# Gated cross-attention and three-layer feed-forward block over 256-token chunks

A Trainium2 kernel in raw Bass, and a series of changes to it. Each change is traced through the code, then its result is given.

The kernel takes the tokens in chunks of 256, two tiles of 128 rows (`TT` is 2), with `D` 512, so `KT` and `G` are 4 and `U` is 8. For the first chunk PE, ACT, the DVE and Pool follow the list `FIRST`: PE transposes and multiplies into eight PSUM banks, and ACT and the DVE split each tile transposed by a `T1`, `CT` or `T2` item into a high and a low float16 half in `xT` or `hT`. The kinds `T1`, `CT` and `T2` are these cuts: PE counts them on `first_turned`, ACT on `first_hi`, the DVE on `first_lo`. Before PE reuses a bank in `FIRST`, `user_before` finds the previous user and `released` gives the semaphore and count that free it. After `FIRST`, a loop over `SLOTS` runs the feed-forward layers and weaves in the attention of the following chunk.

## The inputs

The reference program's inputs, by name, type and shape:

~~~text
x: float32 [2, 2048, 512]
ctx_1024: float32 [2, 128, 512]
g_xattn: float32 [1]
g_ffn: float32 [1]
L0_xattn_Wq: float32 [512, 512]
L0_xattn_Wk: float32 [512, 512]
L0_xattn_Wv: float32 [512, 512]
L0_xattn_Wo: float32 [512, 512]
L0_xattn_bq: float32 [512]
L0_xattn_bk: float32 [512]
L0_xattn_bv: float32 [512]
L0_xattn_bo: float32 [512]
L0_ffn_k0: bool [1024, 2048]
L0_ffn_k1: bool [2048, 2048]
L0_ffn_k2: bool [2048, 512]
L0_ffn_s0: float32 []
L0_ffn_s1: float32 []
L0_ffn_s2: float32 []
~~~

## The kernel

This version passes the check below. Parts that the changes do not touch are left out, as marked.

~~~python
from contextlib import ExitStack
import concourse.bass as bass
from concourse import mybir
P = 128
def gated_block_kernel(nc: bass.Bass, x, ctx, g_xattn, g_ffn, Wq, Wk, Wv, Wo, bq, bk, bv, bo,
                       k0, k1, k2, s0, s1, s2, out):
    f32, f16, f8 = mybir.dt.float32, mybir.dt.float16, mybir.dt.float8e5
    u8, u32 = mybir.dt.uint8, mybir.dt.uint32
    ALU = mybir.AluOpType
    ACT = mybir.ActivationFunctionType
    AX = mybir.AxisListType
    TOKENS, D = x.shape
    KEYS_ALL = ctx.shape[0]
    BATCHES = KEYS_ALL // P
    F = k1.shape[0]
    HEAD = 32
    HEADS = D // HEAD
    KT = D // P
    FT = F // P
    G = HEADS // 4
    CHUNK = 256
    TT = CHUNK // P
    CHUNKS = TOKENS // CHUNK
    PER_BATCH = CHUNKS // BATCHES
    U = G * TT
    VW = 2 * HEAD + 2
    EPS = 1e-5
    XS = 64.0
    HS = 32.0
    W0S = 2.0
    WS = 256.0
    VS = 16.0
    PS = 1024.0
    W1S = 2.0 ** -11
    OUTS = 4.0 / (HS / 2 * W1S)
    SCALE = HEAD ** -0.5
    PAIRS = FT // 2
    GROUPS = PAIRS // 2
    HALF = CHUNK // 2
    QW = 2 * P
    A_L11, A_L12, A_S4, A_L22, A_S1, A_S2, A_S3 = range(7)
    B_R11, B_R22, B_R21, B_T1, B_T3, B_T2, B_T4 = range(7)
    A, B, C = range(3)
    STEPS = [(A_L11, B_R11, A, True), (A_L12, B_R21, B, True), (A_S2, B_T2, A, False),
# ... lines 45 to 47 left out
    PLAIN = [(0, (0, 1)), (0, (2, 3)), (0, (4, 5)), (0, (6, 7)), (1, (0, 1, 2)), (1, (3, 4, 5)), (1, (6, 7))]
    PLAIN_ENDS = (3, 6)
    SLOTS = [("L0", i, 0) for i in range(PAIRS)] + [("L2P", GROUPS - 1, h) for h in range(2)]
# ... lines 51 to 54 left out
    WEAVE = {}
    def weave(slot, kind, n, ahead=1):
        WEAVE.setdefault(slot, []).append((ahead, (kind, n)))
# ... lines 58 to 72 left out
    for woven_in, later in ((QUERIES, 0), (QUERIES_0, 3)):
        for g in range(G):
            woven_in.setdefault(1 + 2 * g + later, []).extend([(1, ("Q", g)), (1, ("QS", g))])
        for g, slot in enumerate((3 + later, 5 + later, 13, 17)):
            woven_in.setdefault(slot, []).append((1, ("QL", g)))
    QUERIES_0[0] = [(1, (kind, t)) for kind in ("N1", "T1") for t in range(TT)]
    LOOP_ITEMS = [item for where in (QUERIES, WEAVE) for slot in sorted(where) for _, item in where[slot]]
    def woven(s, f):
        items = (QUERIES if f else QUERIES_0).get(s, []) + WEAVE.get(s, [])
        if f == CHUNKS - 2:
            items = [(ahead, item) for ahead, item in items if ahead == 1 and item[0] != "LOAD"]
        return items
    def first(*items):
        return [(0, (kind, n)) for kind, n in items]
    FIRST = first(("LN", 0), ("LN", 1), ("N1", 0), ("N1", 1), ("WARM", 14), ("T1", 0), ("T1", 1), ("CQ", 0), ("CQ", 1),
                  ("CQ", 2), ("CQ", 3), ("CX", 0), ("CX", 1), ("WARM", 6), ("SCALARS", 0), ("Q", 0), ("Q", 1),
                  ("QP", 0), ("QD", 0), ("K", 0), ("KP", 0), ("QP", 1), ("KM", 0), ("K", 1), ("KP", 1), ("KM", 1),
                  ("QD", 1), ("Q", 2), ("K", 2), ("S", 0))
    EARLY = {0: first(("QP", 2), ("KP", 2), ("KM", 2), ("QD", 2)),
             1: first(("QP", 3), ("KP", 3), ("KM", 3), ("QD", 3)), 2: first(("VP", 0)),
             5: first(("KP", 4)), 6: first(("KP", 5)), 7: first(("KP", 6)), 8: first(("KP", 7))}
    MIDDLE = {0: first(("Q", 3), ("K", 3), ("V", 0)), 1: first(("V", 1), ("CO", 0)), 2: first(("CO", 1), ("CL", 0)),
              3: first(("CO", 2), ("CL", 1), ("BO", 0)), 4: first(("K", 4), ("CO", 3), ("CL", 2), ("XB", 0)),
              5: first(("K", 5), ("CL", 3), ("XB", 1)), 6: first(("K", 6)), 7: first(("K", 7), ("WO", 0)),
              8: first(("N2", 0), ("W0", 0)), 9: first(("T2", 0))}
    for k in range(U + 2):
        FIRST += EARLY.get(k, [])
        FIRST += first(*((kind, k + ahead) for kind, ahead in (("S", 1), ("EX", 0)) if 0 <= k + ahead < U))
        FIRST += first(("PV", k - 2)) if k > 2 else []
        FIRST += MIDDLE.get(k, [])
        FIRST += first(("PT", k - 1)) if 0 <= k - 1 < U else []
        FIRST += first(("PV", 0)) if k == 2 else []
        FIRST += first(("CT", 0)) if k == 5 else []
    FIRST += first(("CT", 1), ("W0", 1), ("V", 2), ("WO", 1), ("L0T", 0), ("L0T", 1), ("V", 3)) + [(1, ("LN", 0))]
    FIRST += first(("N2", 1)) + [(1, ("LN", 1))] + first(("T2", 1), ("L0T", 2))
    FIRST_ITEMS = [item for a, item in FIRST if a == 0]
    FIRST_FFN = {1: ("W0", 2), 3: ("W0", 3), 5: ("VP", 1)}
    LATE_WEIGHTS = ({6: (0, 0), 11: (1, 0), 13: (0, 1), 16: (0, 2), 18: (2, 0), 20: (0, 3), 22: (1, 1), 24: (0, 4),
                     26: (1, 2), 28: (3, 0), 30: (1, 3), 32: (1, 4), 34: (2, 1), 36: (2, 2), 38: (2, 3), 40: (3, 1)},
                    {11: (2, 4), 25: (3, 2), 29: (3, 3), 33: (3, 4)})
    def unit(n, a):
        return divmod(n, TT) if a else (n % G, n // G)
    ON_PE = ("Q", "S", "PV", "WO")
    LOOP_BANK = {item: 5 + n % 3 for n, item in enumerate(i for i in LOOP_ITEMS if i[0] in ON_PE)}
    KIND_BANKS = {"CX": (4, 5), "V": (4, 4), "S": (0, 1), "PT": (2, 3), "PV": (4, 5), "T1": (2, 3), "CT": (2, 3), "WO": (0, 7)}
    FIRST_BANK = {item: KIND_BANKS[item[0]][item[1] % 2] for item in FIRST_ITEMS if item[0] in KIND_BANKS}
    FIRST_BANK.update((item, 6 + n % 2)
                      for n, item in enumerate(i for i in FIRST_ITEMS if i[0] in ("Q", "K", "T2")))
    FIRST_BANK.update((item, item[1]) for item in FIRST_ITEMS if item[0] == "L0T")
    def user_before(items, bank, item):
        before = [i for i in items[:items.index(item)] if bank.get(i) == bank[item]]
        return before[-1] if before else None
    es = ExitStack()
    with es:
        def sb(name, shape, dt):
            return es.enter_context(nc.sbuf_tensor(name, shape, dt))
        def sem(name):
            return es.enter_context(nc.semaphore(name))
        def pair_of(name):
            return [sem(name + "0"), sem(name + "1")]
        W0 = sb("W0", [P, KT, F], f8)
        W1 = sb("W1", [P, GROUPS, 7, PAIRS, QW], f8)
        W2 = sb("W2", [P, FT, D], f8)
        Wq_hi, Wq_lo = sb("Wq_hi", [P, KT, D], f16), sb("Wq_lo", [P, KT, D], f16)
        Wo_hi, Wo_lo = sb("Wo_hi", [P, KT, D], f16), sb("Wo_lo", [P, KT, D], f16)
        Kst = sb("Kst", [P, HEADS, BATCHES, P], f16)
        V = sb("V", [P, BATCHES, HEADS, VW], f16)
# ... lines 140 to 144 left out
        Y = sb("Y", [P, TT, D], f32)
        X = sb("X", [P, TT, D], f32)
        R = sb("R", [P, TT, D], f32)
# ... lines 148 to 156 left out
        PT = sb("PT", [P, 2, 8, P], f16)
# ... lines 158 to 186 left out
        KHL = F_flat[:, 0:KT * BATCHES * P].bitcast(f16).rearrange("p (a k n) -> p a k n", a=2, k=KT)
# ... lines 188 to 190 left out
        banks = [es.enter_context(nc.psum_tensor(f"bank{n}", [P, 512], f32)) for n in range(8)]
        q_dram = nc.dram_tensor("q_bounce", (G, 2, HEAD, 4, CHUNK), f16, kind="Internal").ap()
        k_dram = nc.dram_tensor("k_bounce", (2, HEAD, KT, 4, BATCHES * P), f16, kind="Internal").ap()
# ... lines 194 to 211 left out
        wo_step, wo_mv, wo_var, wo_rstd, n2_ready = (sem(n) for n in (
            "wo_step", "wo_mv", "wo_var", "wo_rstd", "n2_ready"))
        first_turned, first_hi, first_lo = sem("first_turned"), sem("first_hi"), sem("first_lo")
        xs_hi, xs_lo, crossed = sem("xs_hi"), sem("xs_lo"), pair_of("crossed")
        q_done, q_split, q_lo = sem("q_done"), sem("q_split"), sem("q_lo")
# ... lines 217 to 221 left out
        wo_done, xb_ready, x1_ready = sem("wo_done"), sem("xb_ready"), sem("x1_ready")
        l0_done, l0_relu, l0_step, l0_t, l0_hi, l0_lo = (sem(n) for n in (
            "l0_done", "l0_relu", "l0_step", "l0_t", "l0_hi", "l0_lo"))
        l1_done, l1_copy, l1_sum, h1_hi, h1_lo = (sem(n) for n in (
            "l1_done", "l1_copy", "l1_sum", "h1_hi", "h1_lo"))
        l2_done, l2_last, out_ready = sem("l2_done"), sem("l2_last"), sem("out_ready")
        NU, NT, NG, NX = U, TT, G, 3 * TT
        NP, NL1, NC, NH, NL2 = PAIRS, 7 * GROUPS, 3 * GROUPS, 4 * GROUPS, 2 * GROUPS
        CUT = {"T1": 0, "CT": TT, "T2": 2 * TT}
        FIRST_CUT = {item: n + 1 for n, item in enumerate(i for i in FIRST_ITEMS if i[0] in CUT)}
        def nth(chunk, per_chunk, n):
            return chunk * per_chunk + (n + 1)
        def nth_sent(chunk, per_chunk, n, each=16):
            return ((chunk - 1) * (per_chunk // 2) + (n // 2 + 1)) * each
        tanh_x, tanh_f, _, fin_part, sgn0, _, h_scale, _, _, fin, wo_scale, abs0, abs1 = (
            c[:, n:n + 1] for n in range(13))
        def query_home(n, a):
            return Qhl_later[:, n - 2] if a == 0 and n >= 2 else Qhl[:, n % 2]
        def wait_apart(engine, semaphore, value):
            engine.wait_ge(semaphore, value)
            engine.nop(nofuse=True)
        def mask_keys(engine, n, hl, semaphore):
            engine.tensor_tensor(
                Kb[:, hl, n, :].rearrange("p (j k) -> p j k", j=4),
                KHL[:, hl, n, 0:P].rearrange("p (o k) -> p o k", o=1).to_broadcast([P, 4, P]),
                own_head[:, :].rearrange("p (j o) -> p j o", o=1).to_broadcast([P, 4, P]),
                ALU.mult).then_inc(semaphore, 1)
# ... lines 249 to 252 left out
        def by_rows(w):
            return w.rearrange("(k p) n -> p k n", p=P)
        def to_all(v, n):
            return v.rearrange("(a n) -> a n", a=1).to_broadcast([P, n])
        k1_rows = k1.rearrange("(k p) (a q n) -> q a p k n", p=P, a=2, q=GROUPS)
        def load_k1(engine, q):
            for a in range(2):
                engine.dma_start(
                    W1[:, q, 2 * a:2 * a + 2].rearrange("p b i n -> p (b i) n").bitcast(u32),
                    k1_rows[q, a]).then_inc(k1_in[q], 16)
        @block.sync
        def _(sp):
            def load(to, source, semaphore):
                sp.dma_start(to, source).then_inc(semaphore, 16)
# ... lines 267 to 290 left out
            def attend(item, a):
                kind, n = item
                if kind in CUT:
# ... lines 294 to 299 left out
                    if kind == "T2":
                        wait_apart(sp, l0_done, nth(a - 1, NP, NP - 1))
                    dst = hT if kind == "T2" else xT
                    sp.dma_start_transpose(dst[:, :, n * P:(n + 1) * P],
# ... lines 304 to 330 left out
            def keep_x1(a):
                sp.wait_ge(x1_ready, nth(a, NT, NT - 1))
                sp.dma_start(R_flat, X_flat).then_inc(r_copied, 16)
            def store(f):
                sp.wait_ge(out_ready, nth(f, NT, NT - 1))
                sp.dma_start(out_v[f], R_flat).then_inc(out_stored, 16)
# ... lines 337 to 368 left out
            def prepare(item):
                kind, n = item
                if kind == "KP":
                    b, m = divmod(n, KT)
                    pool.wait_ge(k_hi, n + 1)
                    pool.tensor_tensor(KHL[:, 1, m, b * P:(b + 1) * P], Kf[n], KHL[:, 0, m, b * P:(b + 1) * P],
                                       ALU.subtract).then_inc(k_lo, 1)
                if kind == "KM" and n:
                    pool.wait_ge(head_made, 4)
                    mask_keys(pool, n, 0, k_masked_hi)
            def add_bias(a, t):
                pool.tensor_tensor(X[:, t, :], Y[:, t, :], bo_b[:, :], ALU.add).then_inc(xb_ready, 1)
# ... lines 381 to 419 left out
        def _(act):
            def load(to, source, semaphore):
                act.dma_start(to, source).then_inc(semaphore, 16)
# ... lines 423 to 449 left out
            def exponents(n, a, bank):
                act.wait_ge(s_max, nth(a, NU, n))
                if a == 0 and n >= 2:
                    act.wait_ge(p_turned, n - 1)
                if a:
                    act.wait_ge(p_lo, nth(a, NU, n - 2))
                for j in range(4):
                    last = nc.scalar.activation(
                        Pf[:, n % 2, j * P:(j + 1) * P], bank[:, j * P:(j + 1) * P], ACT.Exp,
                        bias=nmax[:, n % 2, j:j + 1], scale=1.0)
                last.then_inc(p_ready, 1)
            def query_parts(n, a, bank):
                act.wait_ge(q_done, nth(a, NG, n))
# ... lines 463 to 468 left out
                if a == 1 and n < 2:
                    act.wait_ge(s_done, nth(0, NU, TT * (n + 2) + TT - 1))
                nc.scalar.activation(query_home(n, a)[:, 0, :], bank[:, 0:CHUNK], ACT.Identity,
                                     bias=bq_c[:, n:n + 1], scale=1 / (XS * WS))
                if a or n:
                    act.wait_ge(q_lo, nth(a, NG, n - 1))
                nc.scalar.activation(Qf[:, :], bank[:, 0:CHUNK], ACT.Identity, bias=bq_c[:, n:n + 1],
                                     scale=1 / (XS * WS)).then_inc(q_split, 1)
            def attend_first(item):
                kind, n = item
                bank = banks[FIRST_BANK[item]] if item in FIRST_BANK else None
                if kind in CUT:
                    act.wait_ge(first_turned, FIRST_CUT[item])
                    if kind == "CT":
                        act.wait_ge(q_done, NG)
                    if kind == "T2":
                        act.wait_ge(const_step, 3)
                    to, scale = (hT, h_scale) if kind == "T2" else (xT, XS if kind == "T1" else 1.0)
                    nc.scalar.activation(to[:, 0:KT, n * P:(n + 1) * P], bank.rearrange("p (k n) -> p k n", k=KT),
                                         ACT.Copy, scale=scale).then_inc(first_hi, 1)
                if kind == "QP":
                    query_parts(n, 0, banks[FIRST_BANK["Q", n]])
                if kind == "EX":
                    exponents(n, 0, banks[FIRST_BANK["S", n]])
                if kind == "PT":
                    act.wait_ge(p_turned, n + 1)
                    if n >= 2:
                        act.wait_ge(pv_done, n - 1)
                    nc.scalar.activation(PT[:, n % 2, 0:4, :], bank.rearrange("p (j n) -> p j n", j=4),
                                         ACT.Copy, scale=PS).then_inc(p_hi, 1)
            def attend(item, a):
# ... lines 500 to 531 left out
            def pair_hi(i, f):
                if f == 0:
                    act.wait_ge(l0_relu, nth(0, NP, i))
                    nc.scalar.activation(H0[:, 0, i, 0:4, :], Fp[:, i % 3, 0:4, :], ACT.Copy).then_inc(l0_hi, 1)
                    return
                act.wait_ge(l0_t, nth(f - 1, NP, i))
                if i == 0:
                    act.wait_ge(l1_done, nth(f - 1, NL1, NL1 - 1))
                nc.scalar.activation(H0[:, 0, i], Fp[:, i % 3, 1:8, :], ACT.Copy).then_inc(l0_hi, 1)
            def take(q, s, f, to, bank):
                act.wait_ge(l1_done, nth(f, NL1, 7 * q + s))
                nc.scalar.activation(to[:, :, :], banks[bank][:, 0:CHUNK].rearrange("p (j n) -> p j n", j=2),
                                     ACT.Copy).then_inc(l1_copy, 1)
            def h1_part(q, half, late, hl):
                return h1[:, q % 2, hl, 2 * half:2 * half + 2, late * HALF:(late + 1) * HALF]
            def plain_half(q, half):
                act.wait_ge(l1_done, nth(0, NL1, 7 * q + PLAIN_ENDS[half]))
                if q >= 2 and half == 0:
                    act.wait_ge(l2_done, 2 * (q - 2) + 2)
                nc.scalar.activation(h1[:, q % 2, 0, 2 * half:2 * half + 2, :],
                                     banks[half][:, :].rearrange("p (j n) -> p j n", j=2), ACT.Relu)\
                    .then_inc(h1_hi, 2)
            def feed(slot, f):
                kind, n, s = slot
                if kind == "L0":
                    if f == 0 and n == 0:
                        act.wait_ge(k_kept, 32)
                    act.wait_ge(l0_done, nth(f, NP, n))
                    if n >= 3:
                        act.wait_ge(l0_lo, nth(f, NP, n - 3))
# ... lines 562 to 617 left out
        def _(dve):
            V_ = nc.vector
# ... lines 620 to 633 left out
            def words(w):
                return w.bitcast(u32)
            def follow_sign():
                sign_bits = w1_mask[:, :]
                V_.tensor_scalar(sign_bits, scal[:, 3:4].bitcast(u32), 31, 7, ALU.logical_shift_right,
                                 ALU.logical_shift_left).then_inc(const_step, 1)
                for n, shift in enumerate((8, 16)):
                    dve.wait_ge(const_step, 5 + n)
                    V_.scalar_tensor_tensor(out=sign_bits, in0=sign_bits, scalar=shift, in1=sign_bits,
                                            op0=ALU.logical_shift_left, op1=ALU.bitwise_or)\
                        .then_inc(const_step, 1)
                dve.wait_ge(const_step, 7)
                dve.wait_ge(masks_made, 2)
                V_.tensor_tensor(sign_bits, sign_bits, eleventh_mask[:, :], ALU.bitwise_xor)\
                    .then_inc(const_step, 1)
                dve.wait_ge(const_step, 8)
            def attend_first(item):
                kind, n = item
                bank = banks[FIRST_BANK[item]] if item in FIRST_BANK else None
                if kind in CUT:
                    dve.wait_ge(first_hi, FIRST_CUT[item])
                    to, scale = (hT, h_scale) if kind == "T2" else (xT, XS if kind == "T1" else 1.0)
                    V_.scalar_tensor_tensor(
                        out=to[:, KT:2 * KT, n * P:(n + 1) * P], in0=bank.rearrange("p (k n) -> p k n", k=KT),
                        scalar=scale, in1=to[:, 0:KT, n * P:(n + 1) * P], op0=ALU.mult, op1=ALU.subtract)\
                        .then_inc(first_lo, 1)
                if kind == "PT":
                    dve.wait_ge(p_hi, n + 1)
                    V_.scalar_tensor_tensor(
                        out=PT[:, n % 2, 4:8, :], in0=bank.rearrange("p (j n) -> p j n", j=4), scalar=PS,
                        in1=PT[:, n % 2, 0:4, :], op0=ALU.mult, op1=ALU.subtract).then_inc(p_lo, 1)
                if kind == "PV":
                    g, t = unit(n, 0)
                    v = bank.rearrange("p (j n) -> p j n", j=4)
# ... lines 668 to 678 left out
            def attend(item, a):
# ... lines 680 to 683 left out
                if kind == "LN":
# ... lines 685 to 687 left out
                    if n == TT - 1:
                        wait_apart(dve, ln_step, nth(a, NT, TT - 1))
                        for t in range(TT):
                            last = V_.bn_aggr(mv[:, t, :], stats[:, t, :])
                        last.then_inc(ln_mv, 1)
                if kind == "N1":
                    if n == 0:
# ... lines 695 to 711 left out
                if kind == "S":
                    dve.wait_ge(s_done, nth(a, NU, n))
                    V_.tensor_reduce(nmax[:, n % 2, :], bank[:, :].rearrange("p (j k) -> p j k", j=4),
                                     AX.X, ALU.max, negate=True).then_inc(s_max, 1)
                if kind == "PS":
                    dve.wait_ge(p_hi, nth(a, NU, n))
# ... lines 718 to 744 left out
            def pair_lo(i, f):
                dve.wait_ge(l0_hi, nth(f, NP, i))
                rows, of = (slice(0, 4), slice(0, 4)) if f == 0 else (slice(0, 7), slice(1, 8))
                V_.tensor_tensor(H0[:, 1, i, rows, :], Fp[:, i % 3, of, :], H0[:, 0, i, rows, :], ALU.subtract)\
                    .then_inc(l0_lo, 1)
            def add(q, s, f, to, bank):
                dve.wait_ge(l1_done, nth(f, NL1, 7 * q + s))
                V_.tensor_tensor(to[:, :, :], banks[bank][:, 0:CHUNK].rearrange("p (j n) -> p j n", j=2),
                                 to[:, :, :], ALU.add).then_inc(l1_sum, 1)
            def h1_part(q, half, late, hl):
                return h1[:, q % 2, hl, 2 * half:2 * half + 2, late * HALF:(late + 1) * HALF]
            def h1_rest(q, n, f, half, late, source):
                dve.wait_ge(h1_hi, nth(f, NH, 4 * q + n))
                V_.scalar_tensor_tensor(out=h1_part(q, half, late, 1), in0=source, scalar=0.0,
                                        in1=h1_part(q, half, late, 0), op0=ALU.max, op1=ALU.subtract)\
                    .then_inc(h1_lo, 1)
            def plain_rest(q, half):
                dve.wait_ge(h1_hi, 4 * q + 2 * half + 2)
                V_.scalar_tensor_tensor(out=h1[:, q % 2, 1, 2 * half:2 * half + 2, :],
                                        in0=banks[half][:, :].rearrange("p (j n) -> p j n", j=2), scalar=0.0,
                                        in1=h1[:, q % 2, 0, 2 * half:2 * half + 2, :], op0=ALU.max,
                                        op1=ALU.subtract).then_inc(h1_lo, 2)
# ... lines 767 to 804 left out
            def finish(f):
                dve.wait_ge(r_copied, nth(f, 16, 15))
                for t in range(TT):
                    dve.wait_ge(l2_last, nth(f, NT, t))
                    V_.scalar_tensor_tensor(out=R[:, t, :], in0=banks[3 + t][:, :], scalar=fin,
                                            in1=R[:, t, :], op0=ALU.mult, op1=ALU.add)\
                        .then_inc(out_ready, 1)
            def prepare(item):
# ... lines 813 to 826 left out
                if kind == "VP":
                    if n == 0:
                        dve.wait_ge(bv_in, 16)
                    dve.wait_ge(v_done, 2 * n + 2)
                    V_.tensor_tensor(Vf, banks[FIRST_BANK["V", 2 * n]][:, :], bv_b, ALU.add).then_inc(v_float, 1)
                    dve.wait_ge(v_hi, n + 1)
                    V_.scalar_tensor_tensor(
# ... lines 834 to 859 left out
                if kind == "W0":
                    if n == 0:
                        dve.wait_ge(k0_in, 32)
                    for half in range(2):
# ... lines 864 to 871 left out
                        V_.scalar_tensor_tensor(out=a, in0=b, scalar=7, in1=a, op0=ALU.logical_shift_left,
                                                op1=ALU.bitwise_or).then_inc(w0_made, 1)
            def weight_step(q, step):
                Wg, made = W1[:, q], w1_made[q]
# ... lines 876 to 881 left out
                if step == 1:
                    dve.wait_ge(w1_signs, q + 1)
                    V_.tensor_tensor(Wg[:, A_S3], L11, L21, ALU.subtract, saturate=False).then_inc(made, 1)
                if step == 2:
                    V_.scalar_tensor_tensor(out=Wg[:, A_S1], in0=L21, scalar=-1.0, in1=L22, op0=ALU.mult,
                                            op1=ALU.subtract, saturate=False).then_inc(made, 1)
                if step == 3:
                    dve.wait_ge(made, 1)
                    V_.tensor_tensor(Wg[:, A_S2], L22, Wg[:, A_S3], ALU.subtract, saturate=False).then_inc(made, 1)
                if step == 4:
                    dve.wait_ge(made, 3)
                    dve.wait_ge(l1_done, nth(0, NL1, 7 * q + 6))
                    V_.tensor_tensor(Wg[:, A_S4], L12, Wg[:, A_S2], ALU.subtract, saturate=False).then_inc(made, 1)
            def last_weights():
                dve.wait_ge(k2_in, 16)
                dve.wait_ge(masks_made, 2)
                w2 = words(W2[:, :, :].rearrange("p k n -> p (k n)"))
                V_.tensor_scalar(w2, w2, 7, ones_mask[:, :], ALU.logical_shift_left, ALU.bitwise_xor)\
                    .then_inc(w2_made, 1)
            V_.memset(PT[:, 1], 0.0).then_inc(zeros_made, 1)
            V_.memset(own_head[:, :], 0.0).then_inc(head_zero, 1)
            dve.wait_ge(head_zero, 1)
# ... lines 904 to 910 left out
            for f in range(CHUNKS):
                for s, slot in enumerate(SLOTS):
                    if f == 0 and s in FIRST_FFN:
                        prepare(FIRST_FFN[s])
                    feed(slot, f)
                    if f < 2 and s in LATE_WEIGHTS[f]:
# ... lines 917 to 922 left out
                        for ahead, item in woven(s, f):
                            attend(item, f + ahead)
            finish(CHUNKS - 1)
        @block.tensor
        def _(pe):
            mm, turn = nc.tensor.matmul, nc.tensor.transpose
            def released(item, a):
                kind, n = item
                if kind in CUT:
                    return first_lo, FIRST_CUT[item]
                return {"CX": (ctx_taken, n + 1), "K": (k_float, n + 1), "V": (v_float, n // 2 + 1), "PT": (p_lo, n + 1),
                        "Q": (q_split, nth(a, NG, n)), "S": (p_ready, nth(a, NU, n)),
                        "PV": (pv_scaled, nth(a, NU, n)), "WO": (x1_ready, nth(a, NT, n))}[kind]
            def turn_four(bank, of, semaphore):
                for k in range(4):
                    last = turn(bank[:, k * P:(k + 1) * P], of(k), ident[:, :])
                last.then_inc(semaphore, 1)
            def begin(item):
                kind, n = item
                if kind == "WARM":
                    pe.wait_ge(zeros_made, 1)
                    idle = PT[:, 1].rearrange("p a n -> p (a n)")
                    for _ in range(n):
                        mm(banks[1][:, :], idle[:, 0:P], idle[:, 0:4 * P], start=True, stop=True)
                if item not in FIRST_BANK:
                    return
                bank = banks[FIRST_BANK[item]]
                before = user_before(FIRST_ITEMS, FIRST_BANK, item)
                if before is not None and not (kind == "V" and n % 2):
                    pe.wait_ge(*released(before, 0))
                if kind == "CX":
                    if n == 0:
                        pe.wait_ge(ident_made, 1)
                        pe.wait_ge(ctx_in, 16)
                    turn_four(bank, lambda k: ctx_f[:, n, k * P:(k + 1) * P], ctx_turned)
                if kind == "K":
# ... lines 959 to 962 left out
                    for k in range(KT):
                        last = mm(bank[:, 0:P], Wk_f[:, k, m * P:(m + 1) * P], ctxT[:, k, b * P:(b + 1) * P],
                                  start=k == 0, stop=k == KT - 1)
                    last.then_inc(k_done, 1)
                if kind == "V":
                    if n == 0:
# ... lines 969 to 971 left out
                    for k in range(KT):
                        last = mm(bank[:, columns], ctxT[:, k, b * P:(b + 1) * P], Wv_f[:, k, columns],
                                  start=k == 0, stop=k == KT - 1, skip_group_check=True)
                    last.then_inc(v_done, 1)
                if kind == "T1":
                    pe.wait_ge(n1_ready, n + 1)
                    turn_four(bank, lambda k: xn[:, n, k * P:(k + 1) * P], first_turned)
                if kind == "CT":
                    pe.wait_ge(attn_ready, G * (n + 1))
                    turn_four(bank, lambda k: attn[:, n, k * P:(k + 1) * P], first_turned)
                if kind == "T2":
                    pe.wait_ge(n2_ready, n + 1)
                    turn_four(bank, lambda k: xn[:, n, k * P:(k + 1) * P], first_turned)
                if kind == "PT":
                    pe.wait_ge(p_ready, n + 1)
                    turn_four(bank, lambda j: Pf[:, n % 2, j * P:(j + 1) * P], p_turned)
                if kind == "Q":
                    if n == 0:
                        pe.wait_ge(wq_lo, KT)
                        pe.wait_ge(first_lo, FIRST_CUT["T1", TT - 1])
                    queries(n, bank)
                if kind == "S":
                    g, t = unit(n, 0)
                    pe.wait_ge(q_lo, g + 1)
                    pe.wait_ge(k_masked, g + 2)
                    if g > 0:
                        pe.wait_ge(k_masked_hi, g)
                    for i, (hl_q, hl_k) in enumerate(((0, 0), (1, 0), (0, 1), (1, 1))):
                        last = mm(bank[:, :], query_home(g, 0)[:, hl_q, t * P:(t + 1) * P], Kb[:, hl_k, g, :],
                                  start=i == 0, stop=i == 3)
                    last.then_inc(s_done, 1)
                if kind == "PV":
                    if n == 0:
                        pe.wait_ge(v_lo, 1)
                    pe.wait_ge(p_lo, n + 1)
                    weighted(n, bank, 0)
                if kind == "L0T":
                    pe.wait_ge(w0_made, n + 2)
                    pe.wait_ge(first_lo, FIRST_CUT["T2", 0])
                    layer_one(n, 0, P)
                if kind == "WO":
                    if n == 0:
                        pe.wait_ge(wo_lo, KT)
                    pe.wait_ge(first_lo, FIRST_CUT["CT", n])
                    projected(n, bank)
            def layer_one(n, begin, end):
                for half in range(2):
                    o = banks[n % 3][:, half * CHUNK + begin:half * CHUNK + end]
                    tile = n + half * PAIRS
                    for k in range(KT):
                        w = W0[:, k, tile * P:(tile + 1) * P]
                        mm(o, w, hT[:, k, begin:end], start=k == 0, stop=False)
                        last = mm(o, w, hT[:, KT + k, begin:end], start=False, stop=k == KT - 1)
                return last
            def queries(n, bank):
                for k in range(KT):
                    w_h, w_l = (w[:, k, n * P:(n + 1) * P] for w in (Wq_hi, Wq_lo))
                    mm(bank[:, 0:CHUNK], w_h, xT[:, k, :], start=k == 0, stop=False)
                    mm(bank[:, 0:CHUNK], w_h, xT[:, KT + k, :], start=False, stop=False)
                    last = mm(bank[:, 0:CHUNK], w_l, xT[:, k, :], start=False, stop=k == KT - 1)
                last.then_inc(q_done, 1)
            def weighted(n, bank, a):
                batch = a // PER_BATCH
                g, t = unit(n, a)
                for j in range(4):
                    o, v = bank[:, j * P:j * P + VW - 1], V[:, batch, 4 * g + j, 0:VW - 1]
                    mm(o, PT[:, n % 2, j, :], v, start=True, stop=False)
                    last = mm(o, PT[:, n % 2, 4 + j, :], v, start=False, stop=True)
                last.then_inc(pv_done, 1)
            def projected(n, bank):
                for k in range(KT):
                    c_h, c_l = (xT[:, KT * hl + k, n * P:(n + 1) * P] for hl in range(2))
                    mm(bank[:, :], c_h, Wo_hi[:, k, :], start=k == 0, stop=False)
                    mm(bank[:, :], c_h, Wo_lo[:, k, :], start=False, stop=False)
                    last = mm(bank[:, :], c_l, Wo_hi[:, k, :], start=False, stop=k == KT - 1)
                last.then_inc(wo_done, 1)
            def attend(item, a):
                kind, n = item
# ... lines 1050 to 1063 left out
                if kind == "S":
# ... lines 1065 to 1069 left out
                    for j in range(4):
                        last = mm(bank[:, j * P:(j + 1) * P], Qst[:, g % 2, j, t * P:(t + 1) * P],
                                  Kst[:, 4 * g + j, batch, :], start=True, stop=True)
                    last.then_inc(s_done, 1)
                if kind == "PV":
                    pe.wait_ge(p_crossed[n % 2], nth_sent(a, NU, n))
# ... lines 1076 to 1079 left out
            def plain_product(q, s):
                half, pairs = PLAIN[s]
                if s == 0:
                    pe.wait_ge(w1_signs, q + 1)
                if s in (0, 4) and q == 0:
                    pe.wait_ge(l0_relu, NP - 1 + half)
                if s in (0, 4) and q > 0:
                    pe.wait_ge(h1_lo, 4 * (q - 1) + 2 * half + 2)
                for i in pairs:
                    if q == 0:
                        pe.wait_ge(l0_lo, i + 1)
                    for j in range(2):
                        o = banks[half][:, j * CHUNK:(j + 1) * CHUNK]
                        for b in range(2):
                            w = W1[:, q, 2 * half + b, i, j * P:(j + 1) * P]
                            mm(o, w, H0[:, 0, i, 2 * b:2 * b + 2, :], start=i == j == b == 0, stop=False,
                               skip_group_check=True)
                            last = mm(o, w, H0[:, 1, i, 2 * b:2 * b + 2, :], start=False,
                                      stop=i == PAIRS - 1 and b == 1, skip_group_check=True)
                last.then_inc(l1_done, 1)
            def feed(slot, f):
                kind, n, s = slot
                if kind == "L0":
                    if f == 0 and n % 2 == 0:
                        pe.wait_ge(w0_made, n + 2)
                    if n == 0 and f == 0:
                        pe.wait_ge(first_lo, NX)
                    if n == 0 and f:
                        for t in range(TT):
                            pe.wait_ge(crossed[t % 2], nth_sent(f, NX, 2 * TT + t))
                    if n >= 3:
                        pe.wait_ge(l0_relu, nth(f, NP, n - 3))
                    if n < 2 and f == 1:
                        pe.wait_ge(h1_lo, nth(0, NH, NH - 1))
                    if n < 2 and f >= 2:
                        pe.wait_ge(h1_lo, nth(f - 1, NH, NH - 2))
                    if n == 2 and f >= 2:
                        pe.wait_ge(l1_sum, nth(f - 2, NC, NC - 1))
                    begun = f == 0 and ("L0T", n) in FIRST_BANK
                    layer_one(n, P if begun else 0, CHUNK).then_inc(l0_done, 1)
                if kind == "L1" and f == 0:
                    plain_product(n, s)
                    return
                if kind == "L1":
                    a_of, b_of, bank, opens = STEPS[s]
                    if f == 1 and s == P1:
                        pe.wait_ge(w1_made[n], 4)
                    if s == P1 and n == 0:
                        pe.wait_ge(l0_relu, nth(f, NP, NP - 2))
# ... lines 1129 to 1142 left out
                    for i in range(PAIRS):
                        if s == P1 and n == 0:
                            pe.wait_ge(l0_lo, nth(f, NP, i))
                        for j in range(2):
# ... lines 1147 to 1150 left out
                            last = mm(o, w, H0[:, 1, i, b_of, :], start=False, stop=i == PAIRS - 1,
                                      skip_group_check=True)
                    last.then_inc(l1_done, 1)
            def second_feed(q, h, f, once=False):
                if h == 0:
                    wait_apart(pe, h1_lo, nth(f, NH, 4 * q + 3))
# ... lines 1157 to 1161 left out
                for t in range(TT):
# ... lines 1163 to 1168 left out
                    if q == GROUPS - 1 and h == 1:
                        last.then_inc(l2_last, 1)
                if not (q == GROUPS - 1 and h == 1):
                    last.then_inc(l2_done, 1)
                else:
                    pe.nop(nofuse=True).then_inc(l2_done, 1)
            for a, item in FIRST:
                if a == 0:
# ... lines 1177 to 1190 left out
_INS = ["x", "ctx_1024", "g_xattn", "g_ffn", "L0_xattn_Wq", "L0_xattn_Wk", "L0_xattn_Wv", "L0_xattn_Wo",
        "L0_xattn_bq", "L0_xattn_bk", "L0_xattn_bv", "L0_xattn_bo", "L0_ffn_k0", "L0_ffn_k1",
        "L0_ffn_k2", "L0_ffn_s0", "L0_ffn_s1", "L0_ffn_s2"]
def kernel(**inputs):
# ... lines 1195 to 1200 left out
    for name in _INS:
# ... lines 1202 to 1209 left out
        args.append(nc.dram_tensor(f"in_{name}_dram", a.shape, _mybir.dt.from_np(a.dtype),
                                   kind="ExternalInput").ap())
    shape = inputs["x"].shape
    out = nc.dram_tensor("out_dram", (shape[0] * shape[1], shape[2]), _mybir.dt.float32,
# ... lines 1214 to 1218 left out
~~~

## The check

Each version is built for the chip and then run in the instruction-level simulator with its race detector on. The run must end, and the outputs must be finite and agree with the reference within bounds. A version can fail by a data race (a PSUM bank conflict among them), a semaphore race, a deadlock, NaN or inf, wrong values, a read of memory that it has not written, or a refusal by the build. The simulator fills memory that was never written with NaN and refuses most reads of bytes that still belong to an earlier tile.

## Change 1, to the kernel above

~~~diff
--- before.py
+++ after.py
@@ -94,7 +94,7 @@
     MIDDLE = {0: first(("Q", 3), ("K", 3), ("V", 0)), 1: first(("V", 1), ("CO", 0)), 2: first(("CO", 1), ("CL", 0)),
               3: first(("CO", 2), ("CL", 1), ("BO", 0)), 4: first(("K", 4), ("CO", 3), ("CL", 2), ("XB", 0)),
               5: first(("K", 5), ("CL", 3), ("XB", 1)), 6: first(("K", 6)), 7: first(("K", 7), ("WO", 0)),
-              8: first(("N2", 0), ("W0", 0)), 9: first(("T2", 0))}
+              8: first(("N2", 0)), 9: first(("T2", 0))}
     for k in range(U + 2):
         FIRST += EARLY.get(k, [])
         FIRST += first(*((kind, k + ahead) for kind, ahead in (("S", 1), ("EX", 0)) if 0 <= k + ahead < U))
@@ -103,10 +103,10 @@
         FIRST += first(("PT", k - 1)) if 0 <= k - 1 < U else []
         FIRST += first(("PV", 0)) if k == 2 else []
         FIRST += first(("CT", 0)) if k == 5 else []
-    FIRST += first(("CT", 1), ("W0", 1), ("V", 2), ("WO", 1), ("L0T", 0), ("L0T", 1), ("V", 3)) + [(1, ("LN", 0))]
-    FIRST += first(("N2", 1)) + [(1, ("LN", 1))] + first(("T2", 1), ("L0T", 2))
+    FIRST += first(("CT", 1), ("W0", 0), ("WO", 1)) + [(1, ("LN", 0))] + first(("V", 2), ("V", 3), ("N2", 1))
+    FIRST += [(1, ("LN", 1))] + first(("T2", 1))
     FIRST_ITEMS = [item for a, item in FIRST if a == 0]
-    FIRST_FFN = {1: ("W0", 2), 3: ("W0", 3), 5: ("VP", 1)}
+    FIRST_FFN = {0: ("W0", 1), 1: ("W0", 2), 3: ("W0", 3), 5: ("VP", 1)}
     LATE_WEIGHTS = ({6: (0, 0), 11: (1, 0), 13: (0, 1), 16: (0, 2), 18: (2, 0), 20: (0, 3), 22: (1, 1), 24: (0, 4),
                      26: (1, 2), 28: (3, 0), 30: (1, 3), 32: (1, 4), 34: (2, 1), 36: (2, 2), 38: (2, 3), 40: (3, 1)},
                     {11: (2, 4), 25: (3, 2), 29: (3, 3), 33: (3, 4)})
@@ -114,11 +114,10 @@
         return divmod(n, TT) if a else (n % G, n // G)
     ON_PE = ("Q", "S", "PV", "WO")
     LOOP_BANK = {item: 5 + n % 3 for n, item in enumerate(i for i in LOOP_ITEMS if i[0] in ON_PE)}
-    KIND_BANKS = {"CX": (4, 5), "V": (4, 4), "S": (0, 1), "PT": (2, 3), "PV": (4, 5), "T1": (2, 3), "CT": (2, 3), "WO": (0, 7)}
+    KIND_BANKS = {"CX": (4, 5), "V": (4, 4), "S": (0, 1), "PT": (2, 3), "PV": (4, 5), "T1": (2, 3), "CT": (2, 3), "WO": (0, 1)}
     FIRST_BANK = {item: KIND_BANKS[item[0]][item[1] % 2] for item in FIRST_ITEMS if item[0] in KIND_BANKS}
     FIRST_BANK.update((item, 6 + n % 2)
                       for n, item in enumerate(i for i in FIRST_ITEMS if i[0] in ("Q", "K", "T2")))
-    FIRST_BANK.update((item, item[1]) for item in FIRST_ITEMS if item[0] == "L0T")
     def user_before(items, bank, item):
         before = [i for i in items[:items.index(item)] if bank.get(i) == bank[item]]
         return before[-1] if before else None
@@ -929,7 +928,7 @@
             def released(item, a):
                 kind, n = item
                 if kind in CUT:
-                    return first_lo, FIRST_CUT[item]
+                    return first_lo, CUT[kind] + n + 1
                 return {"CX": (ctx_taken, n + 1), "K": (k_float, n + 1), "V": (v_float, n // 2 + 1), "PT": (p_lo, n + 1),
                         "Q": (q_split, nth(a, NG, n)), "S": (p_ready, nth(a, NU, n)),
                         "PV": (pv_scaled, nth(a, NU, n)), "WO": (x1_ready, nth(a, NT, n))}[kind]
@@ -1005,24 +1004,11 @@
                         pe.wait_ge(v_lo, 1)
                     pe.wait_ge(p_lo, n + 1)
                     weighted(n, bank, 0)
-                if kind == "L0T":
-                    pe.wait_ge(w0_made, n + 2)
-                    pe.wait_ge(first_lo, FIRST_CUT["T2", 0])
-                    layer_one(n, 0, P)
                 if kind == "WO":
                     if n == 0:
                         pe.wait_ge(wo_lo, KT)
                     pe.wait_ge(first_lo, FIRST_CUT["CT", n])
                     projected(n, bank)
-            def layer_one(n, begin, end):
-                for half in range(2):
-                    o = banks[n % 3][:, half * CHUNK + begin:half * CHUNK + end]
-                    tile = n + half * PAIRS
-                    for k in range(KT):
-                        w = W0[:, k, tile * P:(tile + 1) * P]
-                        mm(o, w, hT[:, k, begin:end], start=k == 0, stop=False)
-                        last = mm(o, w, hT[:, KT + k, begin:end], start=False, stop=k == KT - 1)
-                return last
             def queries(n, bank):
                 for k in range(KT):
                     w_h, w_l = (w[:, k, n * P:(n + 1) * P] for w in (Wq_hi, Wq_lo))
@@ -1115,8 +1101,14 @@
                         pe.wait_ge(h1_lo, nth(f - 1, NH, NH - 2))
                     if n == 2 and f >= 2:
                         pe.wait_ge(l1_sum, nth(f - 2, NC, NC - 1))
-                    begun = f == 0 and ("L0T", n) in FIRST_BANK
-                    layer_one(n, P if begun else 0, CHUNK).then_inc(l0_done, 1)
+                    for half in range(2):
+                        o = banks[n % 3][:, half * CHUNK:(half + 1) * CHUNK]
+                        for k in range(KT):
+                            tile = n + half * PAIRS
+                            w = W0[:, k, tile * P:(tile + 1) * P]
+                            mm(o, w, hT[:, k, :], start=k == 0, stop=False)
+                            last = mm(o, w, hT[:, KT + k, :], start=False, stop=k == KT - 1)
+                    last.then_inc(l0_done, 1)
                 if kind == "L1" and f == 0:
                     plain_product(n, s)
                     return
~~~

The change drops the `L0T` items and `layer_one`, reorders `W0`, `V`, `WO` and `N2`, moves the second `WO` to bank 1, and makes `released` count cuts by `CUT`. Two things are to be checked: whether every bank reuse guarded by `released` still follows the DVE's read of that bank, and whether `banks[0]` and `banks[1]` are drained of `WO` results before the first `L0` matmuls.

The DVE raises `first_lo` once per cut in the order of `FIRST`: `("T1", 0)`, `("T1", 1)`, `("CT", 0)`, `("T2", 0)`, `("CT", 1)`, `("T2", 1)`. `user_before` returns a cut for three users only: `("PT", 0)` follows `("T1", 0)`, `("PT", 1)` follows `("T1", 1)`, `("PT", 6)` follows `("CT", 0)`. `CUT[kind] + n + 1` gives 1, 2 and 3, their places in that order. `("WO", 1)` follows `("S", 7)` in bank 1 and awaits `p_ready` 8; `("V", 2)` follows `("PV", 6)` in bank 4 and awaits `pv_scaled` 7. Each guarded reuse follows the read.

`WO` fills banks 0 and 1, and `L0` opens with `pe.wait_ge(first_lo, NX)`, where `NX` is 6. The sixth increment is the DVE's subtraction for `("T2", 1)`, which awaits ACT's sixth `first_hi`. The Trainium skill's page "PSUM — Partial Sum Buffer" lets only ACT and the DVE read PSUM and calls both queues strict FIFO. Both `WO` items stand before `("T2", 1)` in `FIRST`, so the `WO` reads lie behind that count on either engine.

Verdict: it passes the check.

Result: the version passed the check.

## Change 2, on top of change 1

~~~diff
--- before.py
+++ after.py
@@ -477,7 +477,7 @@
                 kind, n = item
                 bank = banks[FIRST_BANK[item]] if item in FIRST_BANK else None
                 if kind in CUT:
-                    act.wait_ge(first_turned, FIRST_CUT[item])
+                    act.wait_ge(first_turned, CUT[kind] + n + 1)
                     if kind == "CT":
                         act.wait_ge(q_done, NG)
                     if kind == "T2":
@@ -928,7 +928,7 @@
             def released(item, a):
                 kind, n = item
                 if kind in CUT:
-                    return first_lo, CUT[kind] + n + 1
+                    return first_lo, FIRST_CUT[item]
                 return {"CX": (ctx_taken, n + 1), "K": (k_float, n + 1), "V": (v_float, n // 2 + 1), "PT": (p_lo, n + 1),
                         "Q": (q_split, nth(a, NG, n)), "S": (p_ready, nth(a, NU, n)),
                         "PV": (pv_scaled, nth(a, NU, n)), "WO": (x1_ready, nth(a, NT, n))}[kind]
~~~

The change makes ACT's wait on `first_turned` count by `CUT[kind] + n + 1` and returns `released` to `FIRST_CUT[item]`. Two things are to be checked: whether the PE can raise `first_turned` to the value ACT awaits at `("T2", 0)` without needing ACT to move on, and whether ACT reads the bank of `("CT", 1)` only after its transposes finish.

PE takes `("T2", 0)` and then directly `("CT", 1)`, its fourth and fifth increments of `first_turned`. ACT meets them in the same order and at `("T2", 0)` awaits 4 + 0 + 1 = 5. Before the transposes of `("CT", 1)`, PE awaits `p_lo` 8 for bank 3's previous user `("PT", 7)`, and `attn_ready` at `G * (n + 1)` = 8. `("PT", 7)` and `("PV", 7)` both stand before `("T2", 0)` in `FIRST`, so ACT's share of them, up to `p_hi` 8, is already behind it. PE reaches 5 while ACT stands still.

At `("CT", 1)` ACT awaits 2 + 1 + 1 = 4, which `("T2", 0)` alone supplies. ACT has, however, passed 5 one item earlier. `turn_four` puts its increment on the fourth transpose, and the Trainium skill's page "TensorE: Matmul & The Clock Gate" has matmuls complete in program order, so the fifth increment means bank 3 is full. Of the cuts, `released` is asked only about `("T1", 0)`, `("T1", 1)` and `("CT", 0)`, which are 1, 2 and 3 by either count.

Verdict: it passes the check.

Result: the version passed the check.

## Change 3, on top of change 2

~~~diff
--- before.py
+++ after.py
@@ -477,7 +477,7 @@
                 kind, n = item
                 bank = banks[FIRST_BANK[item]] if item in FIRST_BANK else None
                 if kind in CUT:
-                    act.wait_ge(first_turned, CUT[kind] + n + 1)
+                    act.wait_ge(first_turned, FIRST_CUT[item])
                     if kind == "CT":
                         act.wait_ge(q_done, NG)
                     if kind == "T2":
@@ -1007,7 +1007,7 @@
                 if kind == "WO":
                     if n == 0:
                         pe.wait_ge(wo_lo, KT)
-                    pe.wait_ge(first_lo, FIRST_CUT["CT", n])
+                    pe.wait_ge(first_lo, CUT["CT"] + n + 1)
                     projected(n, bank)
             def queries(n, bank):
                 for k in range(KT):
~~~

The change returns ACT's wait on `first_turned` to `FIRST_CUT[item]` and makes the PE's wait on `first_lo` before `projected` count by `CUT["CT"] + n + 1`. Two things are to be checked: whether each `first_turned` count covers the transposes ACT then reads, and whether the `first_lo` count for `("WO", 1)` covers both halves of `xT` written for `("CT", 1)`.

PE raises `first_turned` once per cut, on the last transpose of `turn_four`, in the order `("T1", 0)`, `("T1", 1)`, `("CT", 0)`, `("T2", 0)`, `("CT", 1)`, `("T2", 1)`. `FIRST_CUT[item]` numbers that same order from 1 to 6, so ACT awaits 4 at `("T2", 0)` and 5 at `("CT", 1)`. Each Copy follows the transposes it reads.

For `("WO", 1)` the new count is 2 + 1 + 1 = 4. The fourth `first_lo` comes from the DVE's `("T2", 0)`, which awaited `first_hi` 4, raised by ACT's Copy into `hT`. ACT's write of `xT[:, 0:KT, 128:256]` for `("CT", 1)` is its next cut and raises `first_hi` to 5. The other wait of `("WO", 1)`, for `("S", 7)` in bank 1, is `p_ready` 8, also earlier on ACT.

PE goes from the transposes of `("CT", 1)` straight to `projected`, whose first matmul reads `c_h`, the high half of those columns. Nothing orders it after ACT's Copy. The low half is unguarded too, but `c_l` is first read in the third matmul, so the high half is met first.

Verdict: it fails with a data race.

Result: the version failed with a data race.

~~~text
RaceCondition: Single-core race (core 0)
READ(xT) without proper synchronization with prior op WRITE(xT) which is Activation instruction #80, but this READ is only synchronized with Activation instructions through #79.
Prior Instruction I-2408 : ACT Activation wait:S[q_done]>=4 out=[dt.float16@xT_set+128:[[2048, 128], [256, 4], [1, 128]]] in=[dt.float32@bank3_set:[[512, 128], [1, 512]], 0, 1, 0] func=ActivationFunctionType.Copy  update:S[first_hi]++1
Current Instruction I-10297 :  PE Matmult wait:S[first_lo]>=4 out=[dt.float32@bank1_set:[[512, 128], [1, 512]]] in=[dt.float16@Wo_hi_set:[[2048, 128], [1, 512]], dt.float16@xT_set+128:[[2048, 128], [1, 128]]] start_tensor_calc=True stop_tensor_calc=False tile_size=(128, 128) tile_position=(0, 0) 
~~~

## Change 4, on top of change 2

~~~diff
--- before.py
+++ after.py
@@ -477,7 +477,7 @@
                 kind, n = item
                 bank = banks[FIRST_BANK[item]] if item in FIRST_BANK else None
                 if kind in CUT:
-                    act.wait_ge(first_turned, CUT[kind] + n + 1)
+                    act.wait_ge(first_turned, FIRST_CUT[item])
                     if kind == "CT":
                         act.wait_ge(q_done, NG)
                     if kind == "T2":
@@ -650,7 +650,7 @@
                 kind, n = item
                 bank = banks[FIRST_BANK[item]] if item in FIRST_BANK else None
                 if kind in CUT:
-                    dve.wait_ge(first_hi, FIRST_CUT[item])
+                    dve.wait_ge(first_hi, CUT[kind] + n + 1)
                     to, scale = (hT, h_scale) if kind == "T2" else (xT, XS if kind == "T1" else 1.0)
                     V_.scalar_tensor_tensor(
                         out=to[:, KT:2 * KT, n * P:(n + 1) * P], in0=bank.rearrange("p (k n) -> p k n", k=KT),
~~~

The change returns ACT's wait on `first_turned` to `FIRST_CUT[item]` and makes the DVE's wait on `first_hi` count by `CUT[kind] + n + 1`. Two things are to be checked: whether ACT can raise `first_hi` to the value awaited at `("T2", 0)` while the DVE stands there, and whether the DVE reads the high half of `xT` for `("CT", 1)` only after ACT writes it.

The DVE takes `("T2", 0)` before `("CT", 1)` and at the first now awaits `first_hi` 4 + 0 + 1 = 5. ACT, in the same order, awaits `first_turned` 4 and then 5. PE supplies 4, then for `("CT", 1)` awaits `p_lo` 8 from `("PT", 7)` and `attn_ready` 8, whose last unit is `("PV", 7)`; both items precede `("T2", 0)` in `FIRST`. ACT's `const_step` 3 had to arrive before the DVE could leave `("T2", 0)` in the version it starts from as well, and `q_done` 4 comes from the four `Q` items far earlier. ACT raises 4 and 5 while the DVE stands.

At `("CT", 1)` the DVE awaits only 4, but it has already passed 5. ACT's sixth increment, for `("T2", 1)`, cannot be among those five: PE transposes `("T2", 1)` after `("WO", 1)`, which awaits `first_lo` 5, the DVE's own `("CT", 1)`. The five are thus ACT's first five cuts, and the fifth is the Copy into `xT[:, 0:KT, 128:256]` that the subtraction reads.

Verdict: it passes the check.

Result: the version passed the check.

## Change 5, on top of change 2

~~~diff
--- before.py
+++ after.py
@@ -227,7 +227,6 @@
         NU, NT, NG, NX = U, TT, G, 3 * TT
         NP, NL1, NC, NH, NL2 = PAIRS, 7 * GROUPS, 3 * GROUPS, 4 * GROUPS, 2 * GROUPS
         CUT = {"T1": 0, "CT": TT, "T2": 2 * TT}
-        FIRST_CUT = {item: n + 1 for n, item in enumerate(i for i in FIRST_ITEMS if i[0] in CUT)}
         def nth(chunk, per_chunk, n):
             return chunk * per_chunk + (n + 1)
         def nth_sent(chunk, per_chunk, n, each=16):
@@ -650,7 +649,7 @@
                 kind, n = item
                 bank = banks[FIRST_BANK[item]] if item in FIRST_BANK else None
                 if kind in CUT:
-                    dve.wait_ge(first_hi, FIRST_CUT[item])
+                    dve.wait_ge(first_hi, CUT[kind] + n + 1)
                     to, scale = (hT, h_scale) if kind == "T2" else (xT, XS if kind == "T1" else 1.0)
                     V_.scalar_tensor_tensor(
                         out=to[:, KT:2 * KT, n * P:(n + 1) * P], in0=bank.rearrange("p (k n) -> p k n", k=KT),
@@ -928,7 +927,7 @@
             def released(item, a):
                 kind, n = item
                 if kind in CUT:
-                    return first_lo, FIRST_CUT[item]
+                    return first_lo, CUT[kind] + n + 1
                 return {"CX": (ctx_taken, n + 1), "K": (k_float, n + 1), "V": (v_float, n // 2 + 1), "PT": (p_lo, n + 1),
                         "Q": (q_split, nth(a, NG, n)), "S": (p_ready, nth(a, NU, n)),
                         "PV": (pv_scaled, nth(a, NU, n)), "WO": (x1_ready, nth(a, NT, n))}[kind]
@@ -987,7 +986,7 @@
                 if kind == "Q":
                     if n == 0:
                         pe.wait_ge(wq_lo, KT)
-                        pe.wait_ge(first_lo, FIRST_CUT["T1", TT - 1])
+                        pe.wait_ge(first_lo, CUT["T1"] + TT)
                     queries(n, bank)
                 if kind == "S":
                     g, t = unit(n, 0)
@@ -1007,7 +1006,7 @@
                 if kind == "WO":
                     if n == 0:
                         pe.wait_ge(wo_lo, KT)
-                    pe.wait_ge(first_lo, FIRST_CUT["CT", n])
+                    pe.wait_ge(first_lo, CUT["CT"] + n + 1)
                     projected(n, bank)
             def queries(n, bank):
                 for k in range(KT):
~~~

The change removes `FIRST_CUT` and makes the DVE's wait on `first_hi` and the PE's waits on `first_lo`, including those in `released`, count by `CUT`. Two things are to be checked: whether the `first_hi` value awaited at `("T2", 0)` is reachable while the DVE waits, and whether the `first_lo` value awaited before `("WO", 1)` implies that `xT` holds both halves of `("CT", 1)`.

At `("T2", 0)` ACT awaits `first_turned` 5 and the DVE awaits `first_hi` 5. PE takes `("T2", 0)` and then `("CT", 1)`, whose waits, `p_lo` 8 and `attn_ready` 8, rest on `("PT", 7)` and `("PV", 7)`, both earlier in `FIRST`. PE raises `first_turned` to 5, ACT then raises `first_hi` to 4 and 5, and the DVE moves on. The value is reachable.

`("WO", 1)` awaits `first_lo` at 2 + 1 + 1 = 4. The DVE's increments come in the order of `FIRST`, so the fourth is `("T2", 0)` and the fifth is `("CT", 1)`. A count of 4 does imply the high half, because the DVE passed `first_hi` 5 before raising it, and ACT's fifth cut is the Copy for `("CT", 1)`. It says nothing of the low half, which the DVE's next cut, `("CT", 1)`, writes to `xT[:, KT:2 * KT, 128:256]`.

In `projected`, the third matmul of `k` 0 takes `c_l`, which is `xT[:, 4, 128:256]`. PE has no further wait, so this read races with the DVE's subtraction.

Verdict: it fails with a data race.

Result: the version failed with a data race.

~~~text
RaceCondition: Single-core race (core 0)
READ(xT) without proper synchronization with prior op WRITE(xT) which is DVE instruction #102, but this READ is only synchronized with DVE instructions through #101.
Prior Instruction I-5902 : DVE TensorScalarPtr wait:S[first_hi]>=4 out=[dt.float16@xT_set+1152:[[2048, 128], [256, 4], [1, 128]]] in=[dt.float32@bank3_set:[[512, 128], [1, 512]], 1, dt.float16@xT_set+128:[[2048, 128], [256, 4], [1, 128]]] op0=AluOpType.mult reverse0=False op1=AluOpType.subtract reverse1=False apply_transpose=False is_tensor_scalar_addr=False is_scalar_tensor_tensor=True is_tensor_tensor_scan=False negate_second_output=False  update:S[first_lo]++1
[cut]
~~~
